# A change to a kernel

A Trainium2 kernel in raw Bass for eight cores. Each change is traced through the code before it is run; then its result is given, and at the end why.

## The inputs

From the reference program:

~~~python
kernel_name = 'mk_prb_d1_jaxref_2048_6486e7'
def setup_inputs(seed: int = 0):
    np.random.seed(seed)
    _w = jnp.asarray
    def _L0_attn_setup():
        import jax, jax.numpy as jnp
        import numpy as np
        D_MODEL = 2048
        NUM_HEADS = 16
        NUM_GROUPS = 4
        HEAD_DIM = D_MODEL // NUM_HEADS
        ROPE_THETA = 10000.0
        def apply_rope(x):
            B, S, H, Dh = x.shape
            inv_freq = 1.0 / ROPE_THETA ** (jnp.arange(0, Dh, 2, dtype=jnp.float32) / Dh)
            pos = jnp.arange(S, dtype=jnp.float32)
            ang = pos[:, None] * inv_freq[None, :]
            cos = jnp.cos(ang)[None, :, None, :]
            sin = jnp.sin(ang)[None, :, None, :]
            x1 = x[..., 0::2]
            x2 = x[..., 1::2]
            r1 = x1 * cos - x2 * sin
            r2 = x1 * sin + x2 * cos
            return jnp.stack([r1, r2], axis=-1).reshape(B, S, H, Dh)
        key = jax.random.key(seed)
        kx, kq, kk, kv, ko = jax.random.split(key, 5)
        B, S = (4, 4096)
        x = jax.random.normal(kx, (B, S, D_MODEL), dtype=jnp.float32)
        init = 0.02
        Wq = jax.random.normal(kq, (D_MODEL, D_MODEL), dtype=jnp.float32) * init
        Wk = jax.random.normal(kk, (D_MODEL, D_MODEL), dtype=jnp.float32) * init
        Wv = jax.random.normal(kv, (D_MODEL, D_MODEL), dtype=jnp.float32) * init
        Wo = jax.random.normal(ko, (D_MODEL, D_MODEL), dtype=jnp.float32) * init
        return {'x': x, 'Wq': Wq, 'Wk': Wk, 'Wv': Wv, 'Wo': Wo}
    _L0_attn_in = _L0_attn_setup()
    def _L0_ffn_setup():
        import jax, jax.numpy as jnp
        import numpy as np
        DIM = 2048
        HID = 5632
        ZERO_POINT = 128.0
        def _qlinear(x, wq, scale):
            W = (wq.astype(jnp.float32) - ZERO_POINT) * scale[:, None]
            return jnp.einsum('bsd,hd->bsh', x, W)
        key = jax.random.key(seed)
        ks = jax.random.split(key, 7)
        B, S = (4, 2048)
        sg = jax.random.uniform(ks[1], (HID,)) * (0.02 / np.sqrt(DIM)) + 0.0001
        su = jax.random.uniform(ks[3], (HID,)) * (0.02 / np.sqrt(DIM)) + 0.0001
        sd = jax.random.uniform(ks[5], (DIM,)) * (0.02 / np.sqrt(HID)) + 0.0001
        return {'x': jax.random.normal(ks[0], (B, S, DIM), dtype=jnp.float32), 'wq_gate': jax.random.randint(ks[2], (HID, DIM), 0, 256, dtype=jnp.int32), 's_gate': sg, 'wq_up': jax.random.randint(ks[4], (HID, DIM), 0, 256, dtype=jnp.int32), 's_up': su, 'wq_down': jax.random.randint(ks[6], (DIM, HID), 0, 256, dtype=jnp.int32), 's_down': sd}
    _L0_ffn_in = _L0_ffn_setup()
    _d = {
        "L0_attn_x": _L0_attn_in["x"],
        "L0_attn_Wq": _L0_attn_in["Wq"],
        "L0_attn_Wk": _L0_attn_in["Wk"],
        "L0_attn_Wv": _L0_attn_in["Wv"],
        "L0_attn_Wo": _L0_attn_in["Wo"],
        "L0_ffn_wq_gate": _L0_ffn_in["wq_gate"],
        "L0_ffn_s_gate": _L0_ffn_in["s_gate"],
        "L0_ffn_wq_up": _L0_ffn_in["wq_up"],
        "L0_ffn_s_up": _L0_ffn_in["s_up"],
        "L0_ffn_wq_down": _L0_ffn_in["wq_down"],
        "L0_ffn_s_down": _L0_ffn_in["s_down"],
    }
    _x0 = _d["L0_attn_x"]
    _d["L0_attn_x"] = jax.random.normal(jax.random.fold_in(jax.random.key(seed), 1), (2, 8192, 2048), dtype=_x0.dtype)
    del _x0
    return _d
~~~

## The kernel

This version passes the check below. Parts that the changes do not touch are left out, as marked.

~~~python
import numpy as np
import contextlib
import ml_dtypes
import concourse.bass as bass
import concourse.mybir as mybir
from concourse.bass_utils import run_bass_kernel_spmd
F32 = mybir.dt.float32
BF16 = mybir.dt.bfloat16
U8 = mybir.dt.uint8
AF = mybir.ActivationFunctionType
ALU = mybir.AluOpType
AX = mybir.AxisListType
D = 2048
HID = 5632
NH = 16
T = 2048
CH = 1024
NCH = 2
# ... lines 19 to 24 left out
KB = 1024
GP = (10, 12)
GOFF = (0, 10)
NG = len(GP)
X1A, X2B, DAB, S1, SA, SB, S2 = range(7)
# ... lines 30 to 44 left out
        un = Unit(kind, c, len(units), n[kind], nj)
# ... lines 46 to 67 left out
def build_program():
    nc = bass.Bass("TRN2", target_bir_lowering=False)
    dx = nc.dram_tensor("x", [T, D], F32, kind="ExternalInput").ap()
    dwq = nc.dram_tensor("wq", [8, 128, 4096], BF16, kind="ExternalInput").ap()
    dwk = nc.dram_tensor("wk", [8, 128, 4096], BF16, kind="ExternalInput").ap()
    dwv = nc.dram_tensor("wv", [8, 128, 4096], BF16, kind="ExternalInput").ap()
    dwo = nc.dram_tensor("wo", [8, 128, 4096], BF16, kind="ExternalInput").ap()
    dwg = nc.dram_tensor("wg", [22, 128, 4096], U8, kind="ExternalInput").ap()
    dwu = nc.dram_tensor("wu", [22, 128, 4096], U8, kind="ExternalInput").ap()
    dwd = nc.dram_tensor("wd", [8, 128, 11264], U8, kind="ExternalInput").ap()
    dsg = nc.dram_tensor("sg", [44, 128], F32, kind="ExternalInput").ap()
    dsu = nc.dram_tensor("su", [44, 128], F32, kind="ExternalInput").ap()
    dsd = nc.dram_tensor("sd", [16, 128], F32, kind="ExternalInput").ap()
    deye = nc.dram_tensor("eye", [128, 128], F32, kind="ExternalInput").ap()
    dmska = nc.dram_tensor("mska", [9, 128], BF16, kind="ExternalInput").ap()
# ... lines 83 to 88 stand in the diff
        k = names[name] = names.get(name, 0) + 1
        return nc.alloc_sbuf_tensor_at(f"{name}_{k}", shape, dt, offset=BASE + o)
    X7 = at("X7", [128, 7 * 4096], BF16, 0)
    Qb = at("Qb", [128, 16384], BF16, 56 * KB)
    Vb = at("Vb", [128, 16384], BF16, 88 * KB)
# ... lines 94 to 100 stand in the diff
    act7 = at("act7", [128, 7 * 12 * 512], BF16, 116 * KB)
    VTS = at("vT_s", [128, 3 * 528], BF16, 194 * KB)
    ON = [at("o_n", [128, 512], BF16, 198 * KB + 1024 * k) for k in range(3)]
    RAW = {
        "qkv": [at("raw", [128, 4096], BF16, o * KB) for o in (152, 160)],
        "ef": [at("raw", [128, 6144], BF16, o * KB) for o in (56, 68)],
    }
    DF = {
        "qkv": [at("wdf", [128, 5120], BF16, o * KB) for o in (174, 184)],
        "first": [at("wdf", [128, 5120], BF16, 182 * KB)],
        "ef": [at("wdf", [128, 7680], BF16, o * KB) for o in (80, 95)],
    }
    SNAP = {
        "qkv": [at("snap", [128, 512], F32, (168 + 2 * k) * KB) for k in range(3)],
        "ef": [at("snap", [128, 512], F32, (110 + 2 * k) * KB) for k in range(3)],
    }
    STW = [at("stw", [128, 2048], F32, o * KB) for o in (176, 184)]
    TMP = at("acttmp", [128, 1024], BF16, 200 * KB)
    G = at("gate", [128, 2048], BF16, 105 * KB)
    ST = {
        "fa": [at("st", [128, 2048], F32, o * KB) for o in (186, 194)],
# ... lines 122 to 128 stand in the diff
        nonlocal m
        m = (m + 63) // 64 * 64
        t = at(name, shape, dt, m)
        m += nbytes
        return t
    eye_f = ata("eye_f", [128, 128], F32, 512)
    eye_b = ata("eye_b", [128, 128], BF16, 256)
# ... lines 136 to 142 left out
    eps_t = ata("eps_t", [128, 1], F32, 16)
    bn6 = ata("bn6", [128, 96], F32, 384)
    mv2 = ata("mv2", [128, 8], F32, 32)
    stdt = ata("stdt", [128, 4], F32, 16)
    rstd = ata("rstd", [128, 4], F32, 16)
    nmr = ata("nmr", [128, 4], F32, 16)
    ri4 = ata("ri4", [128, 12], F32, 48)
    assert BASE + m <= 229376 - 512, f"sbuf over budget: {BASE + m}"
    pq = nc.alloc_psum_tensor("pq", [128, 2048], F32)
    p3 = pq[:, 1536:2048]
    pb4 = nc.alloc_psum_tensor("pb4", [128, 1024], BF16)
    pb5 = nc.alloc_psum_tensor("pb5", [128, 1024], BF16)
    pb6 = nc.alloc_psum_tensor("pb6", [128, 1024], BF16)
    pb7 = nc.alloc_psum_tensor("pb7", [128, 1024], BF16)
    BA = [pq[:, 0:512], pb4[:].bitcast(F32)]
    BB = [pq[:, 512:1024], pb5[:].bitcast(F32)]
# ... lines 159 to 165 stand in the diff
    stx = contextlib.ExitStack()
    def sem(name):
        return stx.enter_context(nc.semaphore(name))
# ... lines 169 to 173 left out
    s_r8 = [sem(f"s_r8{k}") for k in range(2)]
    s_do = [sem(f"s_do{k}") for k in range(2)]
    s_acc = [sem(f"s_acc{k}") for k in range(2)]
# ... lines 177 to 182 stand in the diff
    a_std = sem("a_std")
    v_rc = sem("v_rc")
    v_nmr = sem("v_nmr")
    a_xn = sem("a_xn")
    p_tr = sem("p_tr")
    a_xnt = sem("a_xnt")
    v_xnt = sem("v_xnt")
    v_xs = sem("v_xs")
    p_scl = sem("p_scl")
    a_scl = sem("a_scl")
    p_prod = sem("p_prod")
    v_df = sem("v_df")
    a_ct = sem("a_ct")
    a_sn = sem("a_sn")
    v_c = sem("v_c")
# ... lines 198 to 203 left out
    v_f = sem("v_f")
    p_tp = sem("p_tp")
    v_y = sem("v_y")
# ... lines 207 to 218 left out
    DW = [dwq, dwk, dwv]
    UNITS = schedule()
    PER = len(UNITS) // NCH
    QKV0, WO0 = 0, 24
    EF0 = 32
    FZ0 = PER - 8
    TILES = (0, 4, 1, 5, 2, 6, 3, 7)
# ... lines 226 to 235 left out
    def view(t, off, dims):
        row = t[:].ap[0][0]
        return bass.AP(t, off, [[row, 128]] + dims)
    def operand(un, name, j):
        if un.kind in ("qkv", "gate", "up"):
# ... lines 241 to 260 left out
    def by8(ap):
        return ap.rearrange("p (g i) -> p g i", i=8)
    def issue_x(e, c, k, half):
# ... lines 264 to 271 stand in the diff
        def load_raw(un):
            u = un.u
            if un.kind == "qkv":
                if u - un.c * PER >= 2:
                    e.wait_ge(v_df, 2 * (u - 2) + 2)
                    e.wait_ge(p_prod, 7 * (u - 2) + 2)
                elif un.c > 0:
                    e.wait_ge(p_prod, 7 * PER * un.c)
                src = DW[un.mat][un.pr]
            else:
                if un.op == 0:
                    e.wait_ge(p_av, NBAT * un.c + 15)
                elif un.op == 1:
                    e.wait_ge(p_av, NBAT * un.c + 31)
                else:
                    e.wait_ge(v_df, 2 * (u - 2) + 2)
# ... lines 288 to 293 stand in the diff
                e.wait_ge(v_c, 6 * un.u + 6)
                e.dma_start(scr[un.c, un.op], STW[0][:]).then_inc(s_do[0], 16)
            else:
                e.wait_ge(a_we, 2 * un.i + 2)
                e.wait_ge(v_c, 6 * un.u + 6)
                e.dma_start(scr[un.c, un.op], STW[1][:]).then_inc(s_do[1], 16)
        def load_last(un):
# ... lines 301 to 304 left out
            if un.op >= 2:
                e.wait_ge(v_f, 4 * (un.i - 1))
            else:
                e.wait_ge(p_prod, 7 * (un.c * PER + FZ0))
            e.dma_start(ST["fz"][k][:], scr[un.c, un.op]).then_inc(s_scr[k], 16)
            if un.op >= 2:
                e.wait_ge(s_y[k], 32 * n)
            rows = dx[un.c * CH:(un.c + 1) * CH, :].rearrange("(h p) cc -> p h cc", p=128)
            e.dma_start(XR[k][:].rearrange("p (h cc) -> p h cc", h=8),
                        rows[:, :, un.op * 256:(un.op + 1) * 256]).then_inc(s_res[k], 16)
        def store_last(un):
            k = un.op % 2
            for h in range(2):
                e.wait_ge(v_y, 2 * un.i + h + 1)
                rows = dy[un.c * CH + h * 512:un.c * CH + (h + 1) * 512, :].rearrange("(j p) cc -> p j cc", p=128)
                e.dma_start(rows[:, :, un.op * 256:(un.op + 1) * 256],
# ... lines 321 to 343 stand in the diff
    def gpsimd_program(e):
        e.dma_start(eye_f[:], deye).then_inc(s_eye, 16)
        e.dma_start(scl_stage[0:44, 0:128], dsg).then_inc(s_scl, 16)
        e.dma_start(scl_stage[0:44, 128:256], dsu).then_inc(s_scl, 16)
        e.dma_start(scl_stage[0:16, 256:384], dsd).then_inc(s_scl, 16)
        e.dma_start(mkA[:], dmska).then_inc(s_msk, 16)
        e.dma_start(mkB[:], dmskb).then_inc(s_msk, 16)
        def load_raw(un):
            u = un.u
            e.wait_ge(v_df, 2 * (u - 2) + 2)
            e.wait_ge(p_prod, 7 * (u - 2) + 2)
            if un.kind == "gate":
                src = dwg[GOFF[un.g] + un.j]
            elif un.kind == "up":
                src = dwu[GOFF[un.g] + un.j]
            else:
                src = dwd[un.op][:, GOFF[un.g] * 512:(GOFF[un.g] + un.nj) * 512]
            e.dma_start(RAW["ef"][u % 2][:, 0:un.nj * 512], src).then_inc(s_r8[u % 2], 16)
# ... lines 362 to 368 left out
        for c in range(NCH):
            base = c * PER
# ... lines 371 to 377 left out
    def tensor_program(e):
# ... lines 379 to 391 left out
        def wait_c(w):
# ... lines 393 to 402 left out
            else:
                e.wait_ge(v_f, 4 * w.i + 2)
        def product(un, bank, weights, k, name, first, last):
            for j in range(un.nj):
                if un.kind in ("fa", "fz") and un.op == 0 and j == un.nj - 1 and name in (SB, SA, DAB):
                    e.wait_ge(v_as, 3 * (22 * un.c + GOFF[un.g] + GP[un.g] - 1) + 1 + (SB, SA, DAB).index(name))
                ins = e.matmul(bank[un.u % 2], weights(un, k, j), operand(un, name, j),
                               start=(first and j == 0), stop=(j == un.nj - 1), skip_group_check=True)
            ins.then_inc(p_prod, 1)
        def unit(un):
            u, s = un.u, un.u % 2
            k = u - un.c * PER
            w = UNITS[u - 2] if u >= 2 else None
# ... lines 416 to 422 stand in the diff
                e.wait_ge(a_vt, NBAT * (un.c + 1))
                e.wait_ge(v_at, 20 * un.c + 17)
            if un.kind in ("fa", "fz") and un.op == 0:
# ... lines 426 to 430 left out
            else:
                e.wait_ge(s_raw[s], 16 * loads(un))
# ... lines 433 to 438 stand in the diff
            if un.kind == "qkv" and un.mat == 2:
                scores(un.c, 4 * un.pr)
            if w is not None:
# ... lines 442 to 447 stand in the diff
            product(un, BA, diff, D1, DAB, True, True)
            e.wait_ge(a_sn, 3 * u + 1)
            e.wait_ge(v_df, 2 * u + 2)
            product(un, BB, diff, D5, X2B, False, True)
            if un.kind == "fz" and un.op > 0:
                transposes(UNITS[u - 1])
            if un.kind == "qkv" and un.mat == 2:
                scores(un.c, 4 * un.pr + 1)
            e.wait_ge(a_sn, 3 * u + 2)
            product(un, BC, diff, D2, X1A, False, True)
# ... lines 458 to 468 stand in the diff
        def scores(c, b):
            t = NBAT * c + b
            if b == 0:
                last = UNITS[c * PER + 15]
                e.wait_ge(a_qe, 2 * last.i + 2)
                e.wait_ge(v_c, 6 * last.u + 6)
# ... lines 475 to 482 left out
            e.matmul(pS, mkA[:], mkB[:], start=False, stop=True).then_inc(p_sc, 1)
        def transposes(un):
            s = un.u % 2
            ot = OT[un.op % 2]
            e.wait_ge(v_f, 4 * un.i + 4)
            for h, bank, tiles in ((0, BAh[s], (2, 1)), (1, pb7[:], (0, 3))):
                if h == 1:
                    e.wait_ge(v_y, 2 * un.i)
                for j in range(4):
                    for b in range(2):
                        o = tiles[b] * 512 + j * 128
                        ins = e.transpose(bank[:, j * 256 + b * 128:j * 256 + (b + 1) * 128], ot[:, o:o + 128], eye_b[:])
                ins.then_inc(p_tp, 1)
        e.wait_ge(v_const, 4)
        for c in range(NCH):
            for i in range(8):
                n = 8 * c + i
# ... lines 500 to 519 stand in the diff
                e.wait_ge(a_scl, 1)
                e.transpose(p3[0:128, 44:88], scl_stage[0:44, 128:256], eye_f[0:44, 0:44]).then_inc(p_scl, 1)
                e.wait_ge(a_scl, 2)
                e.transpose(p3[0:128, 88:104], scl_stage[0:16, 256:384], eye_f[0:16, 0:16]).then_inc(p_scl, 1)
                e.wait_ge(a_scl, 3)
            for k in range(WO0):
                unit(UNITS[c * PER + k])
            def product_v(b):
                t = NBAT * c + b
                e.wait_ge(a_vt, t + 1)
# ... lines 530 to 534 left out
                for j in range(4):
                    g = BLOCKS[b] * 4 + j
                    o = (b % 2) * 1024 + j * 256
                    ins = e.matmul(pq[:, o:o + 129], Qb[:, g * 128:(g + 1) * 128],
                                   VTS[:, b % 3 * 528 + j * 132:b % 3 * 528 + j * 132 + 129], start=True, stop=True)
                ins.then_inc(p_av, 1)
            def back(b):
# ... lines 542 to 545 left out
                for j in range(4):
                    ins = e.transpose(pOT[b % 2][:, j * 128:(j + 1) * 128], ON[b % 3][:, j * 128:(j + 1) * 128], eye_b[:])
# ... lines 548 to 550 left out
            e.wait_ge(v_c, 6 * last.u + 6)
            for b in range(NBAT):
# ... lines 553 to 555 left out
                for j in range(4):
                    g = BLOCKS[b] * 4 + j
                    ins = e.transpose(pVT[b % 2][:, j * 128:(j + 1) * 128], Vb[:, g * 128:(g + 1) * 128], eye_b[:])
                ins.then_inc(p_vt, 1)
# ... lines 560 to 562 left out
                    back(b - 2)
            product_v(NBAT - 1)
            back(NBAT - 2)
# ... lines 566 to 572 stand in the diff
            k = u - un.c * PER
            raw, df = RAW[stage(un)][u % 2], df_of(un)
            if un.ct >= 0:
                e.wait_ge(s_r8[u % 2], 16 * loads(un))
            else:
                e.wait_ge(s_raw[u % 2], 16 * loads(un))
            if k < 2:
                e.wait_ge(p_prod, 7 * PER * un.c)
            elif k == WO0:
                e.wait_ge(p_prod, 7 * u)
            elif k == WO0 + 1:
                e.wait_ge(p_vt, NBAT * (un.c + 1))
            elif k == WO0 + 2:
                e.wait_ge(p_av, NBAT * (un.c + 1))
            else:
                e.wait_ge(p_prod, 7 * (u - 2) + 7)
            e.tensor_tensor(view(df, 0, [[n, 3], [1, n]]), view(raw, 0, [[n, 3], [1, n]]),
                            view(raw, 3 * n, [[0, 3], [1, n]]), ALU.subtract).then_inc(v_df, 1)
            e.tensor_tensor(view(df, 3 * n, [[n, 2], [1, n]]), view(raw, n, [[n, 2], [1, n]]),
                            view(raw, 0, [[0, 2], [1, n]]), ALU.subtract).then_inc(v_df, 1)
        def unit(un):
            u, s, i = un.u, un.u % 2, un.i
            k = u - un.c * PER
# ... lines 596 to 601 stand in the diff
            e.wait_ge(v_c, 6 * u + 1)
            e.tensor_tensor(s1[:], s4[:], s1[:], ALU.add).then_inc(v_c, 1)
            if un.kind == "fz":
                e.wait_ge(s_scr[un.op % 2], 16 * (i // 2 + 1))
                ot, st = OT[un.op % 2], ST["fz"][un.op % 2]
                if un.op >= 2:
                    e.wait_ge(p_tp, 2 * (i - 1))
            e.wait_ge(p_prod, 7 * u + 4)
            e.wait_ge(v_c, 6 * u + 2)
            e.tensor_tensor(s4[:], s4[:], BB[s], ALU.subtract).then_inc(v_c, 1)
# ... lines 612 to 664 left out
            if un.kind == "up":
                e.wait_ge(v_c, 6 * u + 6)
                e.scalar_tensor_tensor(act(X2B, un.j), s1[:], suT[:, h1:h1 + 1], G[:, 1536:2048],
                                       ALU.mult, ALU.mult).then_inc(v_a, 1)
# ... lines 669 to 671 left out
                e.tensor_tensor(view(act7, o + SB * 512, [[512, 2], [1, 512]]), tmp,
                                view(act7, o + X2B * 512, [[0, 2], [1, 512]]), ALU.add).then_inc(v_as, 1)
                e.tensor_tensor(view(act7, o + S1 * 512, [[512, 2], [1, 512]]), tmp,
                                view(act7, o + X1A * 512, [[0, 2], [1, 512]]), ALU.add).then_inc(v_as, 1)
                e.tensor_tensor(act(DAB, un.j), act(X1A, un.j), act(X2B, un.j), ALU.subtract).then_inc(v_as, 1)
            if un.kind == "fz":
                e.wait_ge(v_c, 6 * u + 6)
                e.scalar_tensor_tensor(ot[:, 1536:2048], s1[:], sdT[:, o1:o1 + 1], st[:, 1536:2048],
                                       ALU.mult, ALU.add).then_inc(v_f, 1)
        def add_rows(un):
            s, k = un.u % 2, un.op % 2
            e.wait_ge(s_res[k], 16 * (un.i // 2 + 1))
            e.wait_ge(p_tp, 2 * un.i + 1)
# ... lines 685 to 690 stand in the diff
        for c in range(NCH):
            def stats(i):
                n = 8 * c + i
                sl = n % 4
                e.wait_ge(s_x[sl], 32 * (n // 4 + 1))
                if n >= 4:
                    e.wait_ge(a_xn, 2 * (n - 3))
                for j in range(4):
                    ins = e.bn_stats(bn6[:, 24 * sl + 6 * j:24 * sl + 6 * j + 6], xbuf[sl][:, 512 * j:512 * (j + 1)])
                ins.then_inc(v_bn, 1)
                e.wait_ge(v_bn, n + 1)
                e.bn_aggr(mv2[:, 2 * sl:2 * sl + 2], bn6[:, 24 * sl:24 * sl + 24]).then_inc(v_agg, 1)
                if n == 0:
                    e.wait_ge(s_eye, 16)
                    e.tensor_copy(eye_b[:], eye_f[:]).then_inc(v_const, 1)
                e.wait_ge(a_std, n + 1)
                e.reciprocal(rstd[:, sl:sl + 1], stdt[:, sl:sl + 1]).then_inc(v_rc, 1)
                e.wait_ge(v_rc, n + 1)
                e.tensor_scalar(nmr[:, sl:sl + 1], mv2[:, 2 * sl:2 * sl + 1], rstd[:, sl:sl + 1], -1.0,
                                ALU.mult, ALU.mult).then_inc(v_nmr, 1)
            def evict_xnt(i):
# ... lines 712 to 750 stand in the diff
                b = attn[1][:].rearrange("p (h t) -> p h t", t=512)
                x1a, x2a, x1b, x2b = a[:, 0:8, t], a[:, 8:16, t], b[:, 0:8, t], b[:, 8:16, t]
                s1 = asum[S1][:].rearrange("p (h t) -> p h t", t=512)[:, :, t]
                sa = asum[SA][:].rearrange("p (h t) -> p h t", t=512)[:, :, t]
                dab = asum[DAB][:].rearrange("p (h t) -> p h t", t=512)[:, :, t]
                if n == 0:
                    e.wait_ge(a_at, NBAT * c + 8 * (q + 1))
                    e.tensor_tensor(s1, x1a, x1b, ALU.add).then_inc(v_at, 1)
                elif n == 1:
                    e.wait_ge(v_at, 20 * c + 5 * q + 1)
                    e.tensor_tensor(x1b, x1b, x2b, ALU.add).then_inc(v_at, 1)
                elif n == 2:
                    e.tensor_tensor(sa, x1a, x2a, ALU.add).then_inc(v_at, 1)
                elif n == 3:
                    e.tensor_tensor(dab, x1a, x2b, ALU.subtract).then_inc(v_at, 1)
# ... lines 766 to 770 left out
            for b in range(NBAT):
# ... lines 772 to 776 left out
                e.reciprocal(ri4[:, b % 3 * 4:b % 3 * 4 + 4].rearrange("p (g o) -> p g o", o=1),
                             pq[:, o:o + 1024].rearrange("p (g d) -> p g d", d=256)[:, :, 128:129]).then_inc(v_ri, 1)
# ... lines 779 to 781 left out
                e.tensor_tensor(ON[b % 3][:].rearrange("p (g d) -> p g d", d=128),
                                pq[:, o:o + 1024].rearrange("p (g d) -> p g d", d=256)[:, :, 0:128],
                                view(ri4, b % 3 * 4, [[1, 4], [0, 128]]), ALU.mult).then_inc(v_on, 1)
                if b >= 11 and (b - 11) % 8 < 5:
                    attn_sum((b - 11) // 8, (b - 11) % 8)
                if b == 26:
                    diffs(UNITS[c * PER + WO0])
            for n in range(5):
# ... lines 790 to 796 stand in the diff
            e.wait_ge(s_r8[u % 2], 16 * loads(un))
            e.wait_ge(v_df, 2 * u + 2)
            w = view(RAW["ef"][u % 2], 0, [[3 * n, 2], [1, n]])
            e.activation(w, w, AF.Identity, bias=zp_t[:]).then_inc(a_ct, 1)
        def wait_s4(w):
            if w.kind == "up":
                e.wait_ge(v_a, 4 * w.i + 3)
            elif w.kind == "fz":
                e.wait_ge(v_f, 4 * w.i + 3)
            elif w.kind == "gate":
# ... lines 807 to 809 left out
            else:
                e.wait_ge(v_c, 6 * w.u + 5)
        def wait_s1(w):
            if w.kind == "up":
                e.wait_ge(v_a, 4 * w.i + 4)
            elif w.kind == "fz":
                e.wait_ge(v_f, 4 * w.i + 4)
            elif w.kind == "gate":
                e.wait_ge(a_g, 4 * w.i + 4)
            elif w.kind == "fa":
                e.wait_ge(a_f, 4 * w.i + 4)
            else:
                e.wait_ge(v_c, 6 * w.u + 6)
        def unit(un):
            u, s, i = un.u, un.u % 2, un.i
            k = u - un.c * PER
# ... lines 826 to 831 stand in the diff
            e.activation(s3[:], BB[s], AF.Copy).then_inc(a_sn, 1)
            e.wait_ge(p_prod, 7 * u + 2)
            if w is not None:
                wait_s4(w)
            e.activation(s4[:], BC[s], AF.Copy).then_inc(a_sn, 1)
            if un.kind == "qkv" and un.mat == 2:
                exponentials(un.c, 4 * un.pr)
            e.wait_ge(p_prod, 7 * u + 3)
# ... lines 840 to 845 stand in the diff
                if un.mat == 2:
                    exponentials(un.c, 4 * un.pr + 1)
                e.wait_ge(v_c, 6 * u + 4)
                e.activation(qkv_dst(un, 1, 0), by8(BC[s]), AF.Copy).then_inc(a_qe, 1)
# ... lines 850 to 852 left out
            if un.kind == "wo":
# ... lines 854 to 856 left out
                e.wait_ge(v_c, 6 * u + 3)
                e.activation(st[:, 0:512], BB[s], AF.Copy).then_inc(a_we, 1)
                e.wait_ge(v_c, 6 * u + 4)
                e.activation(st[:, 512:1024], BC[s], AF.Copy).then_inc(a_we, 1)
# ... lines 861 to 876 left out
            if un.kind == "fa":
# ... lines 878 to 881 left out
                e.wait_ge(v_c, 6 * u + 3)
                e.activation(st[:, 0:512], BB[s], AF.Copy, scale=sdT[:, o0:o0 + 1]).then_inc(a_f, 1)
                e.wait_ge(v_c, 6 * u + 4)
                e.activation(st[:, 512:1024], BC[s], AF.Copy, scale=sdT[:, o1:o1 + 1]).then_inc(a_f, 1)
                if ahead is not None:
                    center(ahead)
                e.wait_ge(v_c, 6 * u + 5)
                e.activation(st[:, 1024:1536], s4[:], AF.Copy, scale=sdT[:, o0:o0 + 1]).then_inc(a_f, 1)
                e.wait_ge(v_c, 6 * u + 6)
                e.activation(st[:, 1536:2048], s1[:], AF.Copy, scale=sdT[:, o1:o1 + 1]).then_inc(a_f, 1)
        def exponentials(c, b):
            t = NBAT * c + b
# ... lines 894 to 931 stand in the diff
                    e.activation(dst[:], p3[0:128, 44 * k:44 * k + w], AF.Copy).then_inc(a_scl, 1)
            for k in range(WO0):
                unit(UNITS[c * PER + k])
            def put_back(b):
                t = NBAT * c + b
                e.wait_ge(p_ot, t + 1)
                half, at32 = BLOCKS[b] // 16, BLOCKS[b] % 16 * 4
                e.activation(attn[half][:].rearrange("p (h gg i) -> p h gg i", gg=64, i=8)[:, :, at32:at32 + 4, :],
                             pOT[b % 2][:, 0:512].rearrange("p (g h i) -> p h g i", g=4, i=8), AF.Copy).then_inc(a_at, 1)
            for b in range(NBAT):
# ... lines 942 to 945 left out
                e.activation(view(VTS, b % 3 * 528, [[132, 4], [1, 128]]),
                             pVT[b % 2][:, 0:512].rearrange("p (g d) -> p g d", d=128), AF.Copy).then_inc(a_vt, 1)
# ... lines 948 to 1009 left out
~~~

## The check

Each version is built for the chip and then run in the instruction-level simulator with its race detector on. The run must end, and the outputs must be finite and agree with the reference within bounds. A version can fail by a data race, a semaphore race, a deadlock, NaN or inf, wrong values, a read of memory that it has not written, or a refusal by the build. The simulator fills memory that was never written with NaN and refuses most reads of bytes that still belong to an earlier tile.

## Change 1, to the kernel above

~~~diff
--- before.py
+++ after.py
@@ -83,6 +83,7 @@
     dmskb = nc.dram_tensor("mskb", [9, 512], BF16, kind="ExternalInput").ap()
     dy = nc.dram_tensor("y", [T, D], F32, kind="ExternalOutput").ap()
     scr = nc.dram_tensor("scr", [NCH, 8, 128, 2048], F32).ap()
+    xns = nc.dram_tensor("xns", [8, 128, 2048], BF16).ap()
     BASE = 17408
     names = {}
     def at(name, shape, dt, o):
@@ -94,7 +95,10 @@
     Kb = at("Kb", [128, 16384], BF16, 120 * KB)
     xbuf = [at("xbuf", [128, 2048], F32, (56 + 8 * k) * KB) for k in range(4)]
     xn_b = [at("xn_b", [128, 2048], BF16, (88 + 4 * k) * KB) for k in range(4)]
-    TX = at("TX", [128, 8192], BF16, 104 * KB)
+    TX = [at("TX", [128, 8192], BF16, o * KB) for o in (104, 92)]
+    xpre = at("xpre", [128, 2048], F32, 194 * KB)
+    xpre_n = at("xpre_n", [128, 2048], BF16, 194 * KB)
+    xn_l = [at("xn_l", [128, 2048], BF16, o * KB) for o in (24, 28, 32, 36, 56, 60, 64, 80)]
     attn = [at("attn", [128, 8192], BF16, (120 + 16 * k) * KB) for k in range(2)]
     asum = {S1: at("asum", [128, 4096], BF16, 152 * KB), SA: at("asum", [128, 4096], BF16, 160 * KB),
             DAB: at("asum", [128, 4096], BF16, 168 * KB)}
@@ -122,7 +126,7 @@
         "fz": [at("st", [128, 2048], F32, o * KB) for o in (0, 8)],
     }
     OT = [at("outT", [128, 2048], BF16, o * KB) for o in (16, 20)]
-    XR = [at("xres", [128, 2048], F32, o * KB) for o in (24, 32)]
+    XR = [at("xres", [128, 2048], F32, o * KB) for o in (40, 48)]
     scl_stage = at("scl_stage", [44, 384], F32, 120 * KB)
     m = 202 * KB
     def ata(name, shape, dt, nbytes):
@@ -159,7 +163,7 @@
     BC = [pq[:, 1024:1536], pb6[:].bitcast(F32)]
     BF = [p3, p3]
     BAh = [pq[:, 0:512].bitcast(BF16), pb4[:]]
-    PBQ = [pb4, pb5, pb6, pb7]
+    PBQ = [pq[:, 512 * k:512 * (k + 1)].bitcast(BF16) for k in range(4)]
     pS = pb7[:].bitcast(F32)
     pVT = [pb4, pb5]
     pOT = [pb6, pb7]
@@ -177,6 +181,10 @@
     s_scr = [sem(f"s_scr{k}") for k in range(2)]
     s_res = [sem(f"s_res{k}") for k in range(2)]
     s_y = [sem(f"s_y{k}") for k in range(2)]
+    s_pre = sem("s_pre")
+    s_pst = sem("s_pst")
+    s_xl = [sem(f"s_xl{k}") for k in range(8)]
+    a_pn = sem("a_pn")
     v_const = sem("v_const")
     v_bn = sem("v_bn")
     v_agg = sem("v_agg")
@@ -264,8 +272,6 @@
         n = 8 * c + k
         if k >= 4:
             e.wait_ge(a_xn, 2 * (n - 3))
-        elif c > 0:
-            e.wait_ge(p_prod, 7 * PER * c)
         rows = c * CH + TILES[k] * 128 + 64 * half
         e.dma_start(xbuf[n % 4][64 * half:64 * half + 64, :], dx[rows:rows + 64, :]).then_inc(s_x[n % 4], 16)
     def sync_program(e):
@@ -288,6 +294,15 @@
                     e.wait_ge(p_prod, 7 * (u - 2) + 2)
                 src = dwo[un.op]
             e.dma_start(RAW[stage(un)][u % 2][:, 0:4096], src).then_inc(s_raw[u % 2], 16)
+        def load_ahead(i):
+            rows = CH + TILES[i] * 128
+            e.wait_ge(s_pst, 16 * i)
+            e.dma_start(xpre[:], dx[rows:rows + 128, :]).then_inc(s_pre, 16)
+        def store_ahead(i):
+            e.wait_ge(a_pn, i + 1)
+            e.dma_start(xns[i], xpre_n[:]).then_inc(s_pst, 16)
+        def load_rows(i):
+            e.dma_start(xn_l[i][:], xns[i]).then_inc(s_xl[i], 16)
         def store_partial(un):
             if un.op % 2 == 0:
                 e.wait_ge(a_we, 2 * un.i + 2)
@@ -321,23 +336,44 @@
                             XR[k][:, h * 1024:(h + 1) * 1024].rearrange("p (j cc) -> p j cc", j=4)).then_inc(s_y[k], 16)
         for c in range(NCH):
             base = c * PER
-            for k in range(8):
-                issue_x(e, c, k, 0)
-                if k == 3:
-                    load_raw(UNITS[base])
-                    load_raw(UNITS[base + 1])
+            if c == 0:
+                for k in range(8):
+                    issue_x(e, c, k, 0)
+                    if k == 3:
+                        load_raw(UNITS[base])
+                        load_raw(UNITS[base + 1])
+                load_ahead(0)
             for k in range(2, 24 + 2):
                 load_raw(UNITS[base + k])
+                if c == 0 and k % 2 == 1 and k < 18:
+                    store_ahead((k - 3) // 2)
+                if c == 0 and k % 2 == 0 and 4 <= k < 18:
+                    load_ahead((k - 2) // 2)
             for k in range(8):
                 if k + 2 < 8:
                     load_raw(UNITS[base + WO0 + k + 2])
                 store_partial(UNITS[base + WO0 + k])
             load_last(UNITS[base + FZ0])
             load_last(UNITS[base + FZ0 + 1])
+            if c + 1 < NCH:
+                e.wait_ge(s_pst, 16 * 8)
+                for i in range(4):
+                    load_rows(i)
             for k in range(8):
+                if c + 1 < NCH and k == 7:
+                    load_raw(UNITS[base + PER])
+                    load_raw(UNITS[base + PER + 1])
                 store_last(UNITS[base + FZ0 + k])
                 if k + 2 < 8:
                     load_last(UNITS[base + FZ0 + k + 2])
+                if c + 1 < NCH and k == 4:
+                    e.wait_ge(v_df, 2 * (base + FZ0 + 6) + 2)
+                    e.wait_ge(p_prod, 7 * (base + FZ0 + 6) + 2)
+                    for i in range(4, 7):
+                        load_rows(i)
+                if c + 1 < NCH and k == 5:
+                    e.wait_ge(p_prod, 7 * (base + FZ0 + 7))
+                    load_rows(7)
         for k in range(2):
             e.wait_ge(s_y[k], 32 * 4 * NCH)
         e.nop()
@@ -416,7 +452,7 @@
             if k == 0:
                 e.wait_ge(a_xnt, 8 * (un.c + 1))
                 e.wait_ge(v_xnt, 8 * (un.c + 1))
-                e.wait_ge(v_xs, 12 * (un.c + 1))
+                e.wait_ge(v_xs, 5 * un.c + 1)
             if k == WO0:
                 e.wait_ge(v_on, NBAT * (un.c + 1))
                 e.wait_ge(a_at, NBAT * (un.c + 1))
@@ -433,6 +469,8 @@
             product(un, BB, block, 0, SB, True, True)
             if w is not None:
                 wait_c(w)
+            if k == 0:
+                e.wait_ge(v_xs, 5 * un.c + 2)
             if k == WO0:
                 e.wait_ge(v_at, 20 * un.c + 18)
             product(un, BC, block, 3, SA, True, True)
@@ -442,6 +480,8 @@
                 e.wait_ge(v_c, 6 * w.u + 5)
                 if w.kind == "fz":
                     e.wait_ge(v_y, 2 * w.i + 1)
+            if k == 0:
+                e.wait_ge(v_xs, 5 * un.c + 3)
             if k == WO0:
                 e.wait_ge(v_at, 20 * un.c + 19)
             e.wait_ge(v_df, 2 * u + 1)
@@ -458,11 +498,15 @@
             if un.kind == "qkv" and un.mat == 2:
                 scores(un.c, 4 * un.pr + 2)
             e.wait_ge(a_sn, 3 * u + 3)
+            if k == 0:
+                e.wait_ge(v_xs, 5 * un.c + 4)
             if k == WO0:
                 e.wait_ge(v_at, 20 * (un.c + 1))
             product(un, BA, diff, D7, S2, False, True)
             if un.kind == "qkv" and un.mat == 2:
                 scores(un.c, 4 * un.pr + 3)
+            if k == 0:
+                e.wait_ge(v_xs, 5 * un.c + 5)
             if u > 0:
                 e.wait_ge(v_c, 6 * u)
             product(un, BF, diff, D6, S1, True, True)
@@ -500,20 +544,26 @@
                 for h in range(2):
                     g = 2 * n + h
                     pb = PBQ[g % 4]
-                    e.wait_ge(a_xn, g + 1)
+                    if c == 0:
+                        e.wait_ge(a_xn, g + 1)
+                    else:
+                        e.wait_ge(s_xl[i], 16)
                     if i >= 2:
                         if h == 0:
                             e.wait_ge(a_xnt, n - 1)
                         else:
                             e.wait_ge(v_xnt, n - 1)
                     elif c > 0:
-                        e.wait_ge(v_y, 16 * c)
-                        e.wait_ge(v_f, 32 * c)
+                        e.wait_ge(v_y, 16 * c - 2)
+                        if i == 1 and h == 1:
+                            e.wait_ge(v_c, 6 * PER * c)
+                    src = xn_b[n % 4] if c == 0 else xn_l[i]
                     for j in range(8):
                         kc = h * 8 + j
-                        ins = e.transpose(pb[:, j * 128:(j + 1) * 128],
-                                          xn_b[n % 4][:, kc * 128:(kc + 1) * 128], eye_b[:])
+                        ins = e.transpose(pb[:, j * 128:(j + 1) * 128], src[:, kc * 128:(kc + 1) * 128], eye_b[:])
                     ins.then_inc(p_tr, 1)
+                if c > 0 and i == 1:
+                    transposes(UNITS[c * PER - 1])
             if c == 0:
                 e.wait_ge(s_scl, 48)
                 e.transpose(p3[0:128, 0:44], scl_stage[0:44, 0:128], eye_f[0:44, 0:44]).then_inc(p_scl, 1)
@@ -566,7 +616,8 @@
             back(NBAT - 1)
             for k in range(WO0, PER):
                 unit(UNITS[c * PER + k])
-            transposes(UNITS[(c + 1) * PER - 1])
+            if c + 1 == NCH:
+                transposes(UNITS[(c + 1) * PER - 1])
     def vector_program(e):
         def diffs(un):
             u, n = un.u, un.nj * 128
@@ -596,6 +647,8 @@
             s3, s4, s1 = SNAP[stage(un)]
             if k not in (WO0 - 1, PER - 1):
                 diffs(UNITS[u + 1])
+            if un.c == 0 and k < 16 and k % 2 == 1:
+                scale_ahead(k // 2)
             e.wait_ge(a_sn, 3 * u + 2)
             e.tensor_tensor(s4[:], s3[:], s4[:], ALU.add).then_inc(v_c, 1)
             e.wait_ge(a_sn, 3 * u + 3)
@@ -685,6 +738,25 @@
             e.tensor_tensor(XR[k][:, 0:1024], BAh[s], XR[k][:, 0:1024], ALU.add).then_inc(v_y, 1)
             e.wait_ge(p_tp, 2 * un.i + 2)
             e.tensor_tensor(XR[k][:, 1024:2048], pb7[:], XR[k][:, 1024:2048], ALU.add).then_inc(v_y, 1)
+        def stats_ahead(i):
+            n = 8 + i
+            sl = n % 4
+            e.wait_ge(s_pre, 16 * (i + 1))
+            for j in range(4):
+                ins = e.bn_stats(bn6[:, 24 * sl + 6 * j:24 * sl + 6 * j + 6], xpre[:, 512 * j:512 * (j + 1)])
+            ins.then_inc(v_bn, 1)
+            e.wait_ge(v_bn, n + 1)
+            if n >= 4:
+                e.wait_ge(a_std, n - 3)
+            e.bn_aggr(mv2[:, 2 * sl:2 * sl + 2], bn6[:, 24 * sl:24 * sl + 24]).then_inc(v_agg, 1)
+        def scale_ahead(i):
+            n = 8 + i
+            sl = n % 4
+            e.wait_ge(a_std, n + 1)
+            e.reciprocal(rstd[:, sl:sl + 1], stdt[:, sl:sl + 1]).then_inc(v_rc, 1)
+            e.wait_ge(v_rc, n + 1)
+            e.tensor_scalar(nmr[:, sl:sl + 1], mv2[:, 2 * sl:2 * sl + 1], rstd[:, sl:sl + 1], -1.0,
+                            ALU.mult, ALU.mult).then_inc(v_nmr, 1)
         e.memset(eps_t[:], EPS).then_inc(v_const, 1)
         e.memset(shift_t[:], SHIFT).then_inc(v_const, 1)
         e.memset(zp_t[:], -128.0).then_inc(v_const, 1)
@@ -712,39 +784,58 @@
                 n = 8 * c + i
                 pb = PBQ[(2 * i + 1) % 4]
                 e.wait_ge(p_tr, 2 * n + 2)
-                if c > 0:
-                    e.wait_ge(s_y[0], 32 * 4 * c)
-                    e.wait_ge(s_y[1], 32 * 4 * c)
                 col = TILES[i] % 4 * 128
                 if TILES[i] < 4:
-                    dst = view(TX, 4096 + col, [[512, 8], [1, 128]])
+                    dst = view(TX[c], 4096 + col, [[512, 8], [1, 128]])
                 else:
                     dst = view(X7, X2B * 4096 + col, [[512, 8], [1, 128]])
-                e.tensor_copy(dst, pb[:].rearrange("p (k t) -> p k t", t=128)).then_inc(v_xnt, 1)
-            def sums(i):
-                col = TILES[i] % 4 * 128
-                e.wait_ge(a_xnt, 8 * c + i + 1)
-                e.wait_ge(v_xnt, 8 * c + i + 1)
-                tx = view(TX, col, [[4096, 2], [512, 8], [1, 128]])
-                e.tensor_tensor(view(X7, S1 * 4096 + col, [[4096, 2], [512, 8], [1, 128]]), tx,
-                                view(X7, X1A * 4096 + col, [[0, 2], [512, 8], [1, 128]]), ALU.add).then_inc(v_xs, 1)
-                e.tensor_tensor(view(X7, SB * 4096 + col, [[4096, 2], [512, 8], [1, 128]]), tx,
-                                view(X7, X2B * 4096 + col, [[0, 2], [512, 8], [1, 128]]), ALU.add).then_inc(v_xs, 1)
-                e.tensor_tensor(view(X7, DAB * 4096 + col, [[512, 8], [1, 128]]),
-                                view(X7, X1A * 4096 + col, [[512, 8], [1, 128]]),
-                                view(X7, X2B * 4096 + col, [[512, 8], [1, 128]]), ALU.subtract).then_inc(v_xs, 1)
-            for i in range(8):
-                stats(i)
-                if i >= 1:
-                    evict_xnt(i - 1)
-                if i == 3:
-                    diffs(UNITS[c * PER])
-                if i >= 3 and i % 2 == 1:
-                    sums(i - 2)
-            evict_xnt(7)
-            sums(7)
+                e.tensor_copy(dst, pb.rearrange("p (k t) -> p k t", t=128)).then_inc(v_xnt, 1)
+            def x_sum(name):
+                x1a, x2b = X7[:, X1A * 4096:(X1A + 1) * 4096], X7[:, X2B * 4096:(X2B + 1) * 4096]
+                x1b, x2a = TX[c][:, 0:4096], TX[c][:, 4096:8192]
+                dst = X7[:, name * 4096:(name + 1) * 4096]
+                if name == SB:
+                    e.wait_ge(a_xnt, 8 * (c + 1))
+                    e.wait_ge(v_xnt, 8 * (c + 1))
+                    if c > 0:
+                        e.wait_ge(s_y[0], 32 * 4 * c)
+                    e.tensor_tensor(dst, x1b, x2b, ALU.add).then_inc(v_xs, 1)
+                elif name == SA:
+                    e.tensor_tensor(dst, x1a, x2a, ALU.add).then_inc(v_xs, 1)
+                elif name == DAB:
+                    if c > 0:
+                        e.wait_ge(p_tp, 16 * c)
+                    e.tensor_tensor(dst, x1a, x2b, ALU.subtract).then_inc(v_xs, 1)
+                elif name == S2:
+                    if c > 0:
+                        e.wait_ge(s_y[1], 32 * 4 * c)
+                    e.tensor_tensor(dst, x2a, x2b, ALU.add).then_inc(v_xs, 1)
+                else:
+                    e.tensor_tensor(dst, x1a, x1b, ALU.add).then_inc(v_xs, 1)
+            if c == 0:
+                for i in range(8):
+                    stats(i)
+                    if i >= 1:
+                        evict_xnt(i - 1)
+                    if i == 4:
+                        diffs(UNITS[0])
+                evict_xnt(7)
+            else:
+                for i in range(8):
+                    evict_xnt(i)
+                    if i == 1:
+                        add_rows(UNITS[c * PER - 1])
+                    if i == 5:
+                        diffs(UNITS[c * PER])
+            x_sum(SB)
+            x_sum(SA)
+            x_sum(DAB)
+            x_sum(S2)
+            x_sum(S1)
             for k in range(WO0):
                 unit(UNITS[c * PER + k])
+                if c == 0 and k < 16 and k % 2 == 0:
+                    stats_ahead(k // 2)
             def attn_sum(q, n):
                 t = slice(128 * q, 128 * q + 128)
                 a = attn[0][:].rearrange("p (h t) -> p h t", t=512)
@@ -790,7 +881,8 @@
                 attn_sum(3, n)
             for k in range(WO0, PER):
                 unit(UNITS[c * PER + k])
-            add_rows(UNITS[(c + 1) * PER - 1])
+            if c + 1 == NCH:
+                add_rows(UNITS[(c + 1) * PER - 1])
     def scalar_program(e):
         def center(un):
             u, n = un.u, un.nj * 128
@@ -826,6 +918,11 @@
             s3, s4, s1 = SNAP[stage(un)]
             w = UNITS[u - 1] if u > 0 else None
             ahead = UNITS[u + 1] if k + 1 < PER and UNITS[u + 1].ct >= 0 else None
+            if un.c == 0 and k < 16 and k % 2 == 1:
+                n = 8 + k // 2
+                e.wait_ge(v_agg, n + 1)
+                e.activation(stdt[:, n % 4:n % 4 + 1], mv2[:, 2 * (n % 4) + 1:2 * (n % 4) + 2], AF.Sqrt,
+                             bias=eps_t[:]).then_inc(a_std, 1)
             e.wait_ge(p_prod, 7 * u + 1)
             if w is not None:
                 e.wait_ge(v_c, 6 * w.u + 1)
@@ -840,6 +937,11 @@
             if w is not None:
                 wait_s1(w)
             e.activation(s1[:], BA[s], AF.Copy).then_inc(a_sn, 1)
+            if un.c == 0 and k < 16 and k % 2 == 1:
+                sl = k // 2 % 4
+                e.wait_ge(v_nmr, 8 + k // 2 + 1)
+                e.activation(xpre_n[:], xpre[:], AF.Identity, bias=nmr[:, sl:sl + 1],
+                             scale=rstd[:, sl:sl + 1]).then_inc(a_pn, 1)
             if un.kind == "qkv":
                 e.wait_ge(v_c, 6 * u + 3)
                 e.activation(qkv_dst(un, 0, 1), by8(BB[s]), AF.Copy).then_inc(a_qe, 1)
@@ -894,38 +996,41 @@
             e.wait_ge(p_sc, t + 1)
             e.activation(Qb[:, b * 512:(b + 1) * 512], pS, AF.Exp, bias=shift_t[:], scale=RSQ).then_inc(a_exp, 1)
         for c in range(NCH):
-            for i in range(4):
-                issue_x(e, c, i, 1)
             if c == 0:
+                for i in range(4):
+                    issue_x(e, c, i, 1)
                 e.wait_ge(v_const, 3)
             def evict_xnt(i):
                 n = 8 * c + i
                 e.wait_ge(p_tr, 2 * n + 1)
                 if c > 0:
-                    e.wait_ge(s_y[0], 32 * 4 * c)
-                    e.wait_ge(s_y[1], 32 * 4 * c)
+                    e.wait_ge(v_f, 32 * c)
                 col = TILES[i] % 4 * 128
                 if TILES[i] < 4:
                     dst = view(X7, X1A * 4096 + col, [[512, 8], [1, 128]])
                 else:
-                    dst = view(TX, col, [[512, 8], [1, 128]])
-                e.activation(dst, PBQ[(2 * i) % 4][:].rearrange("p (k t) -> p k t", t=128), AF.Copy).then_inc(a_xnt, 1)
-            for i in range(8):
-                n = 8 * c + i
-                sl = n % 4
-                e.wait_ge(v_agg, n + 1)
-                e.activation(stdt[:, sl:sl + 1], mv2[:, 2 * sl + 1:2 * sl + 2], AF.Sqrt, bias=eps_t[:]).then_inc(a_std, 1)
-                e.wait_ge(v_nmr, n + 1)
-                if i >= 4:
-                    e.wait_ge(p_tr, 2 * (n - 3))
-                for h in range(2):
-                    e.activation(xn_b[sl][:, h * 1024:(h + 1) * 1024], xbuf[sl][:, h * 1024:(h + 1) * 1024], AF.Identity,
-                                 bias=nmr[:, sl:sl + 1], scale=rstd[:, sl:sl + 1]).then_inc(a_xn, 1)
-                if i < 4:
-                    issue_x(e, c, i + 4, 1)
-                if i >= 1:
-                    evict_xnt(i - 1)
-            evict_xnt(7)
+                    dst = view(TX[c], col, [[512, 8], [1, 128]])
+                e.activation(dst, PBQ[(2 * i) % 4].rearrange("p (k t) -> p k t", t=128), AF.Copy).then_inc(a_xnt, 1)
+            if c == 0:
+                for i in range(8):
+                    n = 8 * c + i
+                    sl = n % 4
+                    e.wait_ge(v_agg, n + 1)
+                    e.activation(stdt[:, sl:sl + 1], mv2[:, 2 * sl + 1:2 * sl + 2], AF.Sqrt, bias=eps_t[:]).then_inc(a_std, 1)
+                    e.wait_ge(v_nmr, n + 1)
+                    if i >= 4:
+                        e.wait_ge(p_tr, 2 * (n - 3))
+                    for h in range(2):
+                        e.activation(xn_b[sl][:, h * 1024:(h + 1) * 1024], xbuf[sl][:, h * 1024:(h + 1) * 1024], AF.Identity,
+                                     bias=nmr[:, sl:sl + 1], scale=rstd[:, sl:sl + 1]).then_inc(a_xn, 1)
+                    if i < 4:
+                        issue_x(e, c, i + 4, 1)
+                    if i >= 1:
+                        evict_xnt(i - 1)
+                evict_xnt(7)
+            else:
+                for i in range(8):
+                    evict_xnt(i)
             if c == 0:
                 for k, (dst, w) in enumerate(((sgT, 44), (suT, 44), (sdT, 16))):
                     e.wait_ge(p_scl, k + 1)
~~~

### Trace

1. Hunks in order:
   - DRAM `xns` [8,128,2048] is added.
   - `TX` becomes two tensors at 104 and 92 KB. `xpre`/`xpre_n` share 194 KB. `xn_l` holds eight 4 KB slots.
   - `XR` moves from 24/32 KB to 40/48 KB.
   - `PBQ` moves from pb4..pb7 to the four 512-column parts of `pq`.
   - New semaphores are `s_pre`, `s_pst`, `s_xl[8]`, `a_pn`.
   - `issue_x` loses a `p_prod` wait.
   - Sync gains load_ahead/store_ahead/load_rows, and the x loads run for c == 0 only.
   - Tensor's `v_xs` waits are split into 5c+1..5c+5. The x transposes read `xn_l` in chunk 1, and the last unit's transposes go inside chunk 1's loop.
   - Vector gets stats_ahead and scale_ahead, `x_sum` in place of `sums`, and a moved add_rows.
   - Scalar gets Sqrt and normalisation inside odd units, and evictions alone in chunk 1.

2. Look-ahead chain, first trip. `load_ahead(0)` waits `s_pst` 0 and loads xpre. `stats_ahead(0)` (k = 0) waits `s_pre` 16, does bn_stats and raises v_bn to 9. The aggregation for n = 8 waits `a_std` 5, already reached. At k = 1 scalar waits `v_agg` 9 and does Sqrt. Vector waits `a_std` 9 and raises `v_nmr` to 9. Scalar normalises and raises `a_pn` to 1. Sync at k = 3 stores xns[0], and at k = 4 `load_ahead(1)` waits `s_pst` 16. Middle trip, i = 4: the load is at k = 10 behind `s_pst` 64, the store at k = 11. Last trip: load 7 at k = 16 behind 112, store 7 at k = 17. One DMA per semaphore is in flight, so no partial count can mislead.

3. Could that chain deadlock? Sync at k = 3 first issues load_raw for unit 3, which needs unit 1's diffs and early products. store_ahead(0) then waits `a_pn` 1, set in unit 1 after the third snapshot. Unit 2's raw was issued at k = 2, so unit 1's `diffs(UNITS[u + 1])` is fed. At k = 17 the store needs `a_pn` 8 from unit 15, whose inputs are already loaded. No cycle.

4. In-place normalise: `xpre_n` (bf16, 194..198 KB) is written from `xpre` (fp32, 194..202 KB). Element i is read at byte 4i and written at 2i, so writes stay behind reads of an ascending stream. bn_stats is finished through v_bn, v_agg, a_std, v_nmr. Sound.

5. After store 7, who next writes 194 KB? `VTS` lies at 194 KB, 3168 bytes, and scalar writes it in chunk 0's attention. The completion of store 7 is waited for only by `e.wait_ge(s_pst, 16 * 8)` on sync, after the `load_last` calls. No omitted line can name `s_pst`, since it is new. The Trainium skill (DMA page) says completion is not FIFO per issuing engine, so later raw loads on that queue prove nothing. The DMA read of xpre_n and the VTS write are unordered, though many units lie between. A possible race, not the earliest.

6. PBQ in chunk 0. `PBQ[3]` is `pq[:, 1536:2048]` as bf16. `p3 = pq[:, 1536:2048]` is the same bank 3. Transposes: i = 0 uses g 0,1 (banks 0,1), i = 1 uses banks 2,3, i = 2 banks 0,1 again after `a_xnt` 1 and `v_xnt` 1. Last trip, i = 7: g = 14 and 15, banks 2 and 3. The h = 1 half waits `v_xnt` n - 1 = 6, which covers the eviction of i = 5 from bank 3. Within the loop the reuse is guarded.

7. What follows the loop on tensor? After g = 15 raises `p_tr` to 16, the next lines are `if c == 0:`, `e.wait_ge(s_scl, 48)`, `e.transpose(p3[0:128, 0:44], ...)`. `s_scl` counts three tiny DMAs issued at the start. Is there a wait for vector's last eviction? Vector's `evict_xnt(7)` takes `PBQ[(2 * i + 1) % 4]` = PBQ[15 % 4] = PBQ[3], waits `p_tr` 16 and reads all 1024 bf16 columns. Tensor holds only `v_xnt` 6 here. `v_xnt` 8 is first awaited in unit 0 at k == 0, after the scale transposes. The fp32 columns 0..43 are bf16 columns 0..87, inside transpose tile j = 0 of that half.

8. Could another wait order these? The first scale transpose has only `s_scl` before it. The second waits `a_scl` 1, and scalar's first scale copy follows scalar's own `evict_xnt(7)`, which reads PBQ[2]. That says nothing about vector. So the first transpose writes bank 3 while vector still has to read it, straight behind its predecessor on the PE queue. Before the change this half sat in pb7, away from p3. The PSUM page also names a TensorE write against a VectorE read of one bank and quadrant as a collision. Here nothing separates them, and the overwritten columns would hold scales.

9. Chunk 1 remainder. load_rows 0..3 (24..40 KB) come after load_last's wait for `p_prod` 7*FZ0, when X7's products are done; XR now lies at 40..56 KB. Rows 4..6 (56..68 KB) and row 7 (80 KB) wait on products of the last units. The wait `v_y` 16c - 2 and add_rows placed after evictions 0 and 1 agree: evictions precede add_rows on vector, and PBQ[2], PBQ[3] at i = 1 need no v_y beyond 14.

10. Sums in chunk 1: SB (40 KB) waits `s_y[0]` 128, DAB (16..24 KB, over OT) waits `p_tp` 16, S2 (48 KB) waits `s_y[1]`. SA covers xn_l[2..3], already transposed by the time all evictions are counted. These close.

11. Ranking: step 7's unordered write over PBQ[3] is met at the end of chunk 0's x phase, on any schedule, before the possible VTS race. The race detector is forecast to stop there; without it the x2a or x2b columns would be wrong.

Verdict before the run: it fails with a data race (chance of passing: 4 in 100).

### Result

The version failed with a data race.

~~~text
PsumBankConflict: PSUM bank conflict (core 0): DVE READ(pq) and the earlier PE WRITE(pq) both use PSUM bank 3, partitions 0-31, and nothing orders them: the earlier instruction is PE instruction #129 and engine DVE is only synchronized with PE instructions through #128.
Prior Instruction I-1133 :  PE Matmult out=[dt.float32@pq_set+1536:[[2048, 128], [1, 44]]] in=[dt.float32@eye_f_1_105_set:[[128, 44], [1, 44]], dt.float32@scl_stage_1_104_set:[[384, 44], [1, 128]]] start_tensor_calc=True stop_tensor_calc=True is_transpose=True tile_size=(64, 128) tile_position=(0, 0)  update:S[p_scl]++1
Current Instruction I-16044 : DVE TensorCopy out=[dt.bfloat16@X7_1_43_set+4480:[[28672, 128], [512, 8], [1, 128]]] in=[dt.bfloat16@pq_set+3072:[[4096, 128], [1, 1024]]]  update:S[v_xnt]++1
  F
~~~

## Trying a fix

Steps 7 and 8 found this fault. PE instruction #129 is the first scale transpose into `p3`, PSUM bank 3. I-16044 is Vector's `evict_xnt(7)` read of `PBQ[3]`, offset 3072 in bfloat16. The repair is a wait for `v_xnt` 8. Step 5's `VTS` race is mended also.

~~~diff
--- before.py
+++ after.py
@@ -567,4 +567,5 @@
             if c == 0:
                 e.wait_ge(s_scl, 48)
+                e.wait_ge(v_xnt, 8)
                 e.transpose(p3[0:128, 0:44], scl_stage[0:44, 0:128], eye_f[0:44, 0:44]).then_inc(p_scl, 1)
                 e.wait_ge(a_scl, 1)
@@ -837,4 +838,5 @@
                 if c == 0 and k < 16 and k % 2 == 0:
                     stats_ahead(k // 2)
+            e.wait_ge(s_pst, 16 * 8)
             def attn_sum(q, n):
                 t = slice(128 * q, 128 * q + 128)
@@ -1038,4 +1040,5 @@
             for k in range(WO0):
                 unit(UNITS[c * PER + k])
+            e.wait_ge(s_pst, 16 * 8)
             def put_back(b):
                 t = NBAT * c + b
~~~

`v_xnt` 8 follows the last bank 3 read, and Vector reaches it without any scale, so no cycle forms. The `s_pst` 128 waits stand after unit 23 on Vector and Scalar; sync issues store 7 at k = 17, so they end, and the `VTS` writes of both engines follow the store's read. The main risk is a left-out writer of the ones column of `VTS` on another engine or before the look-ahead loads, or a hidden fault in chunk 1. Chance of passing: 77 in 100.

The patched version failed with a data race.

~~~text
RaceCondition: Single-core race (core 0)
WRITE(X7_1_43) without proper synchronization with prior op READ(st_4_99) which is DVE instruction #1150, but this WRITE is only synchronized with DVE instructions through #1149.
Prior Instruction I-18575 : DVE TensorScalarPtr out=[dt.bfloat16@outT_2_101_set+1536:[[2048, 128], [1, 512]]] in=[dt.float32@snap_6_91_set:[[512, 128], [1, 512]], dt.float32@sdT_1_113_set+15:[[16, 128], [1, 1]], dt.float32@st_4_99_set+1536:[[2048, 128], [1, 512]]] op0=AluOpType.mult reverse0=False op1=AluOpType.add reverse1=False apply_transpose=False is_tensor_scalar_addr=False is_scalar_tensor_tensor=True is_tensor_tensor_scan=False negate_second_output=False  update:S[v_f]++1
Current Instruction I-18579 : DVE TensorCopy out=[dt.bfloat16@X7_1_43_set+4096:[[28672, 128], [512, 8], [1, 128]]] in=[dt.bfloat16@pq_set+3072:[[4096, 128], [1, 1024]]]  update:S[v_xnt]++1
~~~

### A second try, on top of the first

The first fault is gone and the second one, which it hid, now shows. I-18575 is the last `fz` unit's final write of `ot`, DVE instruction #1150. It reads `st_4_99` at 1536, the slot at 8 KB. I-18579 is Vector's `evict_xnt(1)` in chunk 1: `TILES[1]` is 4, so it writes `X7` from 4096, which is 8 KB too. The old code waited there for both `s_y`, which lay behind every `v_f`. The change removed them; `p_tr` 20 covers `v_y` 14, `v_c` 6 * PER and Scalar's tile 0 eviction, but Vector is left synchronized only through #1149. Program order on Vector does not count as completion. Scalar's eviction kept `v_f` 32 for this hazard, so Vector's needs the same count before it writes.

~~~diff
--- before.py
+++ after.py
@@ -786,4 +786,6 @@
                 pb = PBQ[(2 * i + 1) % 4]
                 e.wait_ge(p_tr, 2 * n + 2)
+                if c > 0:
+                    e.wait_ge(v_f, 32 * c)
                 col = TILES[i] % 4 * 128
                 if TILES[i] < 4:
~~~

Eight `fz` units raise `v_f` by 4 each, so 32 includes #1150, and all of them precede the evictions on Vector, so the wait ends. The sums have their own waits: `s_y` for the `XR` slots, `p_tp` for `OT`, and `a_xnt` with `v_xnt` for the rows over S1 and SA. The run has reached chunk 1 without a report on the look-ahead. What remains is an unseen hazard later in chunk 1 or wrong values there. Chance of passing: 82 in 100.

The patched version passed the check.

The run confirms the `v_f` wait as a cure; the patched version was not run on a chip. The scale transposes no longer overlap the last eviction.

The `s_pst` waits only add order, since the later raw loads already cover store 7's read; no run tested them alone. "`VTS` writes of both engines" guesses at left-out lines for Vector.

False: `p_tr` 20 does not cover "Scalar's tile 0 eviction", as `a_xnt` is first awaited at i = 2. "kept `v_f` 32": the change added it.

## Why change 1 failed

The rule, from the first message, is that a write and a read by two engines, in one PSUM bank and the same partitions, conflict when nothing orders them. Before the change `PBQ[3]` was `pb7`, a bank apart from `p3`.

The second message gives another rule: a compute instruction's write over bytes that an earlier compute instruction of the same engine reads needs a wait or an explicit drain that covers that read's completion.

A chip could be harmed by the first fault: by the PSUM page such an overlap raises `PSUM_COLLISION` and corrupts reads, and a completed early write replaces x values with scales.

The trace in hindsight. The forecast was right, by the real cause: step 7 decided it, with step 8 ruling out another order.

Step 5 is false in "later raw loads on that queue prove nothing": by the DMA page, when a later descriptor of one queue and engine completes, the earlier one has finished reading. The store and the later raw loads span 128 partitions, so both use 16 engines, and the hazard is only the store's read of `xpre_n`. Its "are unordered" falls with it: the raw loads of units 18 to 23 are issued after store 7, and their full counts are awaited before chunk 0's attention writes `VTS`.

Step 11 is false in "x2a or x2b": tile 7 goes to X2B, so x2b only.

The trace did not raise Vector's missing `v_f` wait before chunk 1's write over `ST["fz"]`. With the bank race cured, the first try's run failed on it; the patched version has the wait and passes.

To carry over. When a rotating set of PSUM buffers is moved to other banks, list every alias of the new banks, and check that the first foreign write after the rotation waits for the last eviction, not only for the evictions awaited inside the loop. When a wait is removed, list every earlier access that it covered, those of the same engine included.
